# A change to a kernel

A Trainium2 kernel in raw Bass. Each change is traced through the code before it is run; then its result is given, and at the end why.

## The inputs

From the reference program:

~~~python
kernel_name = 'mk_audio_tower_d2_tok_audfeat256_r4_0c0dd4'
~~~

The reference program's inputs, by name, type and shape:

~~~text
x: float32 [64, 375, 16]
L0_tok_W: float32 [64, 256]
L0_tok_b: float32 [64]
L0_tok_gamma: float32 [64]
L0_tok_beta: float32 [64]
L0_attn_Wq: float32 [64, 64]
L0_attn_Wk: float32 [32, 64]
L0_attn_Wv: float32 [32, 64]
L0_attn_Wo: float32 [64, 64]
L0_ffn_gate_w: float32 [64, 8]
L0_ffn_gate_b: float32 [8]
L0_ffn_W1: float32 [8, 64, 128]
L0_ffn_b1: float32 [8, 128]
L0_ffn_W2: float32 [8, 128, 64]
L0_ffn_b2: float32 [8, 64]
L1_attn_x_mix: float32 [6, 64]
L1_attn_W_r: float32 [64, 64]
L1_attn_W_k: float32 [64, 64]
L1_attn_W_v: float32 [64, 64]
L1_attn_W_o: float32 [64, 64]
L1_attn_A_w: float32 [64, 64]
L1_attn_B_w: float32 [64, 64]
L1_attn_b_w: float32 [64]
L1_attn_A_a: float32 [64, 64]
L1_attn_B_a: float32 [64, 64]
L1_attn_b_a: float32 [64]
L1_attn_A_g: float32 [64, 128]
L1_attn_B_g: float32 [128, 64]
L1_attn_k_k: float32 [64]
L1_attn_k_a: float32 [64]
L1_attn_r_k: float32 [64]
L1_attn_gn_w: float32 [64]
L1_attn_gn_b: float32 [64]
L1_ffn_route_id: int32 [64]
L1_ffn_Wi: float32 [128, 64]
L1_ffn_bi: float32 [128]
L1_ffn_Wr: float32 [2, 16, 128, 128]
L1_ffn_br: float32 [2, 16, 128]
L1_ffn_Ws: float32 [2, 1, 128, 128]
L1_ffn_bs: float32 [2, 1, 128]
L1_ffn_Wo: float32 [64, 128]
L1_ffn_bo: float32 [64]
~~~

## The kernel

This version passes the check below. Parts that the changes do not touch are left out, as marked.

~~~python
import numpy as np
import concourse.bass as bass
from concourse import mybir
from contextlib import ExitStack
B, S_IN, F_IN = 64, 375, 16
PATCH, STRIDE, D = 16, 8, 64
T = (S_IN - PATCH) // STRIDE + 1
NH, NKV, HD = 8, 4, 8
E, HID = 8, 128
NR = 16
NL = 2
C = 4
PP = B // 2 // C
W = PP * T
LEVELS = (2, 4, 8, 16)
GT = 120
GROUPS_OF_TOKENS = W // GT
RT = 2 * GROUPS_OF_TOKENS
DECAY = -0.6065306597126334
SS_SCALE = 2.0 ** 20
NEG = -1.0e30
GROUPS = [
# ... lines 23 to 31 left out
COL, GROUP_OF, N_CONST = {}, {}, 0
GROUP_RANGE = []
for _g, _names in enumerate(GROUPS):
    _start = N_CONST
    for _n, _w in _names:
        COL[_n] = (N_CONST, _w)
        GROUP_OF[_n] = _g
        N_CONST += _w
    GROUP_RANGE.append((_start, N_CONST))
VECS = ["tok_b", "gamma", "beta", "b_w", "b_a", "k_k", "k_a", "r_k", "gn_w", "gn_b", "bi", "bo",
        "eps_ln", "eps_gn", "zero", "ten_ln2", "mix0", "mix1", "mix2", "mix3", "mix4", "mix5", "eidx", "shared",
        "cw_mid", "cw_low", "rb_mid", "rb_low", "feat0", "feat1", "tok0", "tok1", "tok", "early0", "early1"]
H_, N_ = 0, W
def slot(i):
    return i * W
QBD_, KX_, VD_ = 5 * W, 8 * W, 16 * W
PB_ = VD_ + PP * 2 * NKV * 18
PT_ = PB_ + 512
XT_ = PT_ + 512
CH = T + 1
M4_, L_, TT_, U_, Y_ = slot(11), slot(9), slot(3), slot(19), slot(3)
KR_ = slot(1)
X_, VT_, LT_, TB_, SA_ = ((slot(5), slot(7)), (slot(1), slot(17)), (slot(10), slot(15)),
                               (slot(5), slot(7)), (slot(5), slot(19)))
WG1_ = slot(19) + PP * D
ARENA = WG1_ + 2 * PP * 128
CW_ = slot(13) + 160
G_ = (slot(6), slot(17))
SEMS = """rb_steps r_steps g_steps cst0 cst1 cst2 cst3 cst4 cst_bf ids psum0 init oneka rb_split
r_id r_oh wsI wsum
tok_mm tok_y h0 ln_xc ln_sq ln_var ln_log ln_rs ln_out
q_mm q_mul q_sum q_bd k_mm k_mul k_sum kx v_mm vd s_mm s_max s_sub s_exp pt_mm pt_ev pv_mm o_rec att
attT_mm attT wo_mm h1
gate_mm g_sub g_exp cw cwT_mm c_hi c_r c_mid cwT b2_mm b2_add
hid_mm gelu y_mm cwb_mm cwb y_mul acc
delta xi xa xi_late rk_mm rk vw_mm vw aw_mm aw_aa aw_sg ab_mm ab g_hid g_sig gg_mm gg cs ep em kk0 kk_sq kk_mm kk_cl kk_ln kk_rs
kk bt0 bt tk kp kt kr1 krr krb bon0 bon_mm bon vt_mm vt vd_hi
m_mm m_ev lv1 tt1 ltb ttb lt32 sab x_mm x_ev t_mm t_ev u_mm u_ev y_mm2 y_ev z_mm z_ev w_mm sa o_mm o_ev
gn_a bonb gn_g ro_mm h3 f_mm f_relu r_mm r_relu fo_mm fo out_done""".split()
LNS = ["lt", "l1", "l2", "l3", "gn", "l4"]
SEMS += [f"x{c}" for c in range(C)] + [f"wg{l}_{c}" for l in range(NL) for c in range(C)]
LAG = 2
def schedule():
    order = []
    def stage(*steps):
        for name, i in steps:
            order.extend((name, i, c) for c in range(C))
    def norm(k):
        stage(("mean", k), ("var", k))
    stage(("tok", 0))
    norm(0)
    norm(1)
    stage(("q", 0), ("k", 0), ("v", 0), ("s", 0), ("e", 0))
    units = [(i, c) for i in range(PP) for c in range(C)]
    for n in range(len(units) + LAG):
        if n < len(units):
            i, c = units[n]
            order.append(("t", i, c))
            if i < PP - 1:
                order.append(("s", i + 1, c))
        if n >= LAG:
            i, c = units[n - LAG]
            order.append(("pv", i, c))
        if 1 <= n <= len(units):
            i, c = units[n - 1]
            if i < PP - 1:
                order.append(("e", i + 1, c))
    stage(("attT", 0), ("wo", 0))
    norm(2)
    stage(("gate", 0))
    order.append(("top2", 0, 0))
    stage(("hid", 0), ("hid", 1), ("cwT", 0), ("cw2", 0), ("b2", 0), ("cb", 0), ("y", 0))
    for i in range(1, E):
        stage(("cb", i))
        if i + 1 < E:
            stage(("hid", i + 1))
        stage(("y", i))
# ... lines 109 to 124 left out
ORDER = schedule()
COUNT = {}
for _name, _i, _c in ORDER:
    COUNT[_name, _i, _c] = 1 + sum(1 for key in COUNT if key[0] == _name)
def audio_tower(nc, xT, consts, masks_bf, route, wr, out):
    fp32, bf16, i32 = mybir.dt.float32, mybir.dt.bfloat16, mybir.dt.int32
    ALU, ACT, AX = mybir.AluOpType, mybir.ActivationFunctionType, mybir.AxisListType
    ctx = ExitStack()
    with ctx:
        def sb(name, shape, dt):
            return ctx.enter_context(nc.sbuf_tensor(name, shape, dt))
        sem = {n: ctx.enter_context(nc.semaphore(n)) for n in SEMS}
        K = sb("K", [128, N_CONST], fp32)
        KB = sb("KB", [128, 128 + T + E * 128], bf16)
# ... lines 139 to 145 left out
        smax = sb("smax", [128, C, NH], fp32)
        orec = sb("orec", [128, C, NH], fp32)
        oneka = sb("oneka", [128, 1], fp32)
        PS = ctx.enter_context(nc.psum_tensor("PS", [128, 2 * C, 512], fp32))
        def k(name, lo=0, hi=None, p0=0, p1=128):
            o, w = COL[name]
            return K[p0:p1, o + lo:o + (w if hi is None else hi)]
        def vec(name):
            o = COL["vecs"][0] + VECS.index(name)
            return K[:, o:o + 1]
        def a(c, off, n=W, p0=0, p1=128):
            return arena[p0:p1, c, off:off + n]
        def pair(ap, t=T):
            return ap.rearrange("q (p t) -> q p t", t=t)
        def bank(c, b, n=W, lo=0, p0=0, p1=128):
            return PS[p0:p1, 2 * c + b, lo:lo + n]
        def both(c, n=W):
            return PS[:, 2 * c:2 * c + 2, 0:n]
        def over_pairs(ap, n=PP):
            return ap.unsqueeze(1).broadcast_to([ap.shape[0], n, ap.shape[1]])
        def half(c, off, j, lo, n, rows=T):
            return arena[64 * j:64 * j + rows, c, off + lo:off + lo + n]
        def halves(ap):
            return ap.rearrange("q (b w) -> q b w", b=2)
        def to_bank(c, b, n, j, i, rows):
            return PS[64 * j:64 * j + rows, 2 * c + b, n * i:n * i + n]
        def kr(c):
            return a(c, KR_, 2 * W).rearrange("q (p u t) -> q p u t", u=2, t=T)
        def m2(c):
            return a(c, M4_, 4 * W).rearrange("q (p u t) -> q p u t", u=4, t=T)[:, :, 2, :]
        def values_of(c, hh):
            vd = a(c, VD_, PP * 2 * NKV * 18, 64 * hh, 64 * hh + 64)
            to = vd.rearrange("q (p j g u) -> q p j g u", j=2, g=NKV, u=18)[:, :, :, :, 9 * hh:9 * hh + HD]
            ones = vd.rearrange("q (r u) -> q r u", u=18)[:, :, 9 * hh + HD]
            both_seqs = bank(c, 0, 512, 0, 64 * hh, 64 * hh + 64).rearrange("q (p j g d) -> q p j g d", j=2, g=NKV, d=HD)
            return to, ones, [both_seqs[:, :, j] for j in range(2)]
        def gate(r, n=C * RT * E):
            return a(0, slot(14) + C * RT * E * r, n)
        def part_bf(c, i):
            return a(c, slot(i), W // 2).bitcast(bf16)
        rtmp = a(0, ARENA - 4 * B, 4 * B, 0, 1).rearrange("q (r b) -> q r b", b=B)
        identb, maskb, selb = KB[:, 0:128], KB[:, 128:128 + T], KB[:, 128 + T:]
        LN_EXP = "natural_log_exp_and_others"
        NORM_SLOTS = {p: (slot(2), slot(3)) for p in LNS}
# ... lines 190 to 192 left out
        def _(sp):
            def load_consts(g):
                lo, hi = GROUP_RANGE[g]
                sp.dma_start(K[:, lo:hi], consts[:, lo:hi]).then_inc(sem[f"cst{g}"], 16)
            load_consts(0)
            for c in range(C):
                sp.dma_start(a(c, XT_, 2 * PP * CH), xT[:, c, :]).then_inc(sem[f"x{c}"], 16)
            sp.dma_start(rid[:], route[0:1, :]).then_inc(sem["ids"], 16)
            sp.dma_start(ridb[:], route[0:1, :].broadcast_to([3 * (NR + 1), B])).then_inc(sem["ids"], 16)
            load_consts(1)
            sp.dma_start(KB[:], masks_bf).then_inc(sem["cst_bf"], 16)
            for g in (4, 2, 3):
                load_consts(g)
            sp.wait_ge(sem["r_id"], 1)
            for l in range(NL):
                for c in range(C):
                    if l == 1:
                        sp.wait_ge(sem["h1"], c + 1)
                    for j in range(2):
                        for i in range(PP):
                            b = 32 * j + PP * c + i
                            e = sp.value_load(ride[0:1, b:b + 1], min_val=0, max_val=NR)
                            n = PP * j + i
                            dst = WG0[:, 2 * PP * c + n, :] if l == 0 else a(c, WG1_ + 128 * n, 128)
                            sp.dma_start(dst, wr[:, bass.ds(e * 128 + l * (NR + 1) * 128, 128)]).then_inc(
                                sem[f"wg{l}_{c}"], 16)
            for c in range(C):
                sp.wait_ge(sem["fo"], c + 1)
                sp.dma_start(out[:, c * W:(c + 1) * W], a(c, slot(6))).then_inc(sem["out_done"], 16)
            sp.wait_ge(sem["out_done"], 16 * C)
        @block.gpsimd
        def _(pool):
            g = nc.gpsimd
            for c in range(C):
                g.memset(a(c, QBD_, 3 * W), 0.0)
                g.memset(a(c, PB_, 512), 1.0)
                g.memset(a(c, VD_, PP * 2 * NKV * 18), 0.0).then_inc(sem["init"], 1)
            def shared_plus_identity():
                pool.wait_ge(sem["cst4"], 16)
                pool.wait_ge(sem["cst1"], 16)
                for l in range(NL):
                    ws = k("Ws", 128 * l, 128 * l + 128)
                    g.tensor_tensor(ws, ws, k("identf"), ALU.add).then_inc(sem["wsI"], 1)
            def add_shared(l, c):
                pool.wait_ge(sem["wsI"], l + 1)
                pool.wait_ge(sem[f"wg{l}_{c}"], 16 * 2 * PP)
                w = WG0[:, 2 * PP * c:2 * PP * (c + 1), :] if l == 0 else a(c, WG1_, 2 * PP * 128).rearrange(
                    "q (b n) -> q b n", n=128)
                shared = k("Ws", 128 * l, 128 * l + 128).unsqueeze(1).broadcast_to([128, 2 * PP, 128])
                g.tensor_tensor(w, w, shared, ALU.add).then_inc(sem["wsum"], 1)
            for name, i, c in ORDER:
                n = COUNT[name, i, c]
                if name == "q":
                    pool.wait_ge(sem["q_mul"], n)
                    g.tensor_tensor(a(c, slot(2)), a(c, slot(2)), a(c, slot(3)), ALU.add).then_inc(sem["q_sum"], 1)
                elif name == "k":
                    pool.wait_ge(sem["k_mul"], n)
                    g.tensor_tensor(a(c, slot(4)), a(c, slot(4)), a(c, PT_), ALU.add).then_inc(sem["k_sum"], 1)
                elif name == "s":
                    pool.wait_ge(sem["k_sum"], COUNT["k", 0, c])
                    g.tensor_tensor(a(c, KX_ + i * W).rearrange("q (h t) -> q h t", t=T),
                                    a(c, slot(4) + i * T, T).unsqueeze(1).broadcast_to([128, NH, T]),
                                    k("headmask").unsqueeze(2).broadcast_to([128, NH, T]), ALU.mult).then_inc(sem["kx"], 1)
                    if (i, c) == (PP - 1, C - 1):
                        shared_plus_identity()
                        for cc in range(C):
                            add_shared(0, cc)
                elif name == "y":
                    pool.wait_ge(sem["y_mul"], n)
                    if i:
                        pool.wait_ge(sem["acc"], COUNT["y", i - 1, c])
                    g.tensor_tensor(a(c, H_), a(c, H_), a(c, slot(3 + i % 2)), ALU.add).then_inc(sem["acc"], 1)
                elif name == "mixes":
                    pool.wait_ge(sem["xa"], n)
# ... lines 267 to 274 left out
                elif name == "m":
# ... lines 276 to 283 left out
                    tt2 = a(c, TT_ + 2 * p0 * T, W).rearrange("q (p t) -> q p t", t=2 * T)
                    g.tensor_tensor(tt2, tt2, over_pairs(k("eye2"), PP // 2), ALU.add).then_inc(sem["tt1"], 1)
                elif name == "lx" and i == 0:
                    add_shared(1, c)
# ... lines 288 to 291 left out
        def _(act):
            s = nc.scalar
            loaded = [None]
            def tables(name):
                if loaded[0] != name:
                    s.preload_act_table_set(name)
                    loaded[0] = name
            tables(LN_EXP)
            act.wait_ge(sem["cst0"], 16)
            for name, i, c in ORDER:
# ... lines 302 to 305 left out
                elif name == "mean":
                    sq = NORM_SLOTS[LNS[i]][1]
                    act.wait_ge(sem["ln_xc"], n)
                    s.activation(a(c, sq), bank(c, 0), ACT.Square).then_inc(sem["ln_sq"], 1)
                elif name == "var":
                    sq = NORM_SLOTS[LNS[i]][1]
                    tables(LN_EXP)
                    act.wait_ge(sem["ln_var"], n)
                    s.activation(a(c, sq), bank(c, 1), ACT.Ln,
                                 bias=vec("eps_gn" if LNS[i] == "gn" else "eps_ln")).then_inc(sem["ln_log"], 1)
                    act.wait_ge(sem["ln_log"], n)
                    s.activation(a(c, sq), a(c, sq), ACT.Exp, scale=-0.5).then_inc(sem["ln_rs"], 1)
                elif name == "q":
                    if c == 0:
                        act.wait_ge(sem["init"], C)
                    act.wait_ge(sem["q_sum"], n)
                    for j in range(2):
                        r0, r1 = 64 * j, 64 * j + 64
                        qb = a(c, QBD_, PP * 128, r0, r1).rearrange("q (p t) -> q p t", t=128)
                        last = s.copy(qb[:, :, 64 * j:64 * j + T], pair(a(c, slot(2), W, r0, r1)))
                    last.then_inc(sem["q_bd"], 1)
                elif name == "v":
                    act.wait_ge(sem["v_mm"], n)
                    to, ones, source = values_of(c, 1)
                    s.copy(ones, vec("tok")[64:128, :].broadcast_to([64, PP * 2 * NKV]))
                    for j in range(2):
                        last = s.activation(to[:, :, j], source[j], ACT.Copy, scale=vec("tok")[64:128, :])
                    last.then_inc(sem["vd_hi"], 1)
                elif name == "e":
                    pb = a(c, PB_, 512).rearrange("q (h t) -> q h t", t=64)[:, :, 0:T]
                    tables(LN_EXP)
                    act.wait_ge(sem["s_sub"], COUNT["s", i, c])
                    s.activation(pb, pb, ACT.Exp).then_inc(sem["s_exp"], 1)
                elif name == "t":
                    act.wait_ge(sem["pt_mm"], n)
                    s.copy(a(c, PT_, 512).rearrange("q (r t) -> q r t", t=64)[:, :, 0:T],
                           bank(c, 1, 512).rearrange("q (r t) -> q r t", t=64)[:, :, 0:T]).then_inc(sem["pt_ev"], 1)
                elif name == "attT":
                    act.wait_ge(sem["attT_mm"], n)
                    s.copy(a(c, slot(4)), bank(c, 0)).then_inc(sem["attT"], 1)
                elif name == "top2":
                    tables(LN_EXP)
                    act.wait_ge(sem["g_sub"], n)
                    s.activation(gate(0), gate(0), ACT.Exp).then_inc(sem["g_exp"], 1)
                elif name == "cwT":
                    act.wait_ge(sem["cwT_mm"], n)
                    s.copy(part_bf(c, 10), bank(c, 1)).then_inc(sem["c_hi"], 1)
                elif name == "cw2":
                    act.wait_ge(sem["c_r"], n)
                    s.copy(part_bf(c, 11), a(c, slot(5))).then_inc(sem["c_mid"], 1)
                elif name == "hid":
                    tables("gelu_and_others")
# ... lines 358 to 360 left out
                elif name == "cb":
                    act.wait_ge(sem["cwb_mm"], n)
                    s.copy(a(c, slot(8 + i % 2)), bank(c, 1)).then_inc(sem["cwb"], 1)
                elif name == "mixes":
                    act.wait_ge(sem["delta"], n)
# ... lines 366 to 368 left out
                elif name == "rk":
                    act.wait_ge(sem["rk_mm"], n)
                    s.copy(halves(a(c, slot(9), 2 * W)), both(c)).then_inc(sem["rk"], 1)
                elif name == "vw":
                    tables("sigmoid_and_others")
# ... lines 374 to 386 left out
                elif name == "gh":
                    tables("sigmoid_and_others")
                    act.wait_ge(sem["g_hid"], n)
                    s.activation(halves(a(c, slot(16), 2 * W)), both(c), ACT.Sigmoid).then_inc(sem["g_sig"], 1)
                elif name == "gg":
                    act.wait_ge(sem["gg_mm"], n)
                    s.copy(a(c, slot(16)), bank(c, 0)).then_inc(sem["gg"], 1)
                elif name == "kk":
                    tables(LN_EXP)
# ... lines 396 to 404 left out
                elif name == "kb":
                    act.wait_ge(sem["kk"], n)
                    s.copy(kr(c)[:, :, 0, 0:1], pair(a(c, slot(3)))[:, :, 0:1]).then_inc(sem["krb"], 1)
                elif name == "m":
                    act.wait_ge(sem["m_ev"], n)
# ... lines 410 to 442 left out
                elif name == "o":
                    act.wait_ge(sem["o_mm"], n)
                    s.copy(a(c, slot(9)), bank(c, 0)).then_inc(sem["o_ev"], 1)
                elif name == "f":
                    act.wait_ge(sem["f_mm"], n)
                    s.activation(halves(a(c, slot(2), 2 * W)), both(c), ACT.Relu, bias=vec("bi")).then_inc(sem["f_relu"], 1)
                elif name == "r":
                    act.wait_ge(sem["r_mm"], n)
                    s.activation(halves(a(c, slot(4 if i == 0 else 2), 2 * W)), both(c), ACT.Relu).then_inc(
                        sem["r_relu"], 1)
        @block.vector
        def _(dve):
# ... lines 455 to 458 left out
            dve.wait_ge(sem["cst0"], 16)
            v.tensor_scalar(oneka[:], vec("k_a"), -1.0, 1.0, ALU.mult, ALU.add).then_inc(sem["oneka"], 1)
            def route_ids():
                rows = 3 * (NR + 1)
                dve.wait_ge(sem["ids"], 32)
                v.tensor_scalar(rtmp[:, 0, :], rid[:], 0.0, None, ALU.is_ge).then_inc(sem["r_steps"], 1)
                v.tensor_scalar(rtmp[:, 1, :], rid[:], float(NR - 1), None, ALU.is_le).then_inc(sem["r_steps"], 1)
                v.tensor_scalar(rtmp[:, 2, :], rid[:], float(-NR), None, ALU.add).then_inc(sem["r_steps"], 1)
                v.tensor_scalar(oneh[:], ridb[:], vec("eidx")[0:rows, :], vec("shared")[0:rows, :],
                                ALU.is_equal, ALU.max).then_inc(sem["r_oh"], 1)
                dve.wait_ge(sem["r_steps"], 2)
                v.tensor_tensor(rtmp[:, 3, :], rtmp[:, 0, :], rtmp[:, 1, :], ALU.mult).then_inc(sem["r_steps"], 1)
                dve.wait_ge(sem["r_steps"], 4)
                v.tensor_tensor(rtmp[:, 0, :], rtmp[:, 3, :], rtmp[:, 2, :], ALU.mult).then_inc(sem["r_steps"], 1)
                dve.wait_ge(sem["r_steps"], 5)
                v.tensor_scalar(ride[:], rtmp[:, 0, :], float(NR), None, ALU.add).then_inc(sem["r_id"], 1)
            def split_biases():
                rows = 3 * (NR + 1)
# ... lines 477 to 481 left out
                v.scalar_tensor_tensor(out=rb, in0=hi, scalar=vec("rb_mid")[0:rows, :], in1=rb, op0=ALU.mult,
                                       op1=ALU.add).then_inc(sem["rb_steps"], 1)
                dve.wait_ge(sem["rb_steps"], 2)
                v.tensor_copy(hi, rb).then_inc(sem["rb_steps"], 1)
                dve.wait_ge(sem["rb_steps"], 3)
                v.scalar_tensor_tensor(out=out_, in0=hi, scalar=vec("rb_low")[0:rows, :], in1=rb, op0=ALU.mult,
                                       op1=ALU.add).then_inc(sem["rb_split"], 1)
            route_ids()
            small = RT * E
            for name, i, c in ORDER:
                n = COUNT[name, i, c]
                if name == "var":
# ... lines 494 to 497 left out
                    if LNS[i] == "lt":
                        dve.wait_ge(sem["ln_out"], n)
                        v.tensor_scalar(a(c, H_), a(c, dst), vec("gamma"), vec("beta"), ALU.mult,
                                        ALU.add).then_inc(sem["h0"], 1)
                    if LNS[i] == "gn":
                        dve.wait_ge(sem["ln_out"], n)
                        dve.wait_ge(sem["bonb"], c + 1)
                        v.scalar_tensor_tensor(out=a(c, dst), in0=a(c, dst), scalar=vec("gn_w"), in1=a(c, slot(8)),
                                               op0=ALU.mult, op1=ALU.add).then_inc(sem["gn_a"], 1)
                    if LNS[i] == "l3":
                        d, x = pair(a(c, slot(2))), pair(a(c, N_))
                        dve.wait_ge(sem["ln_out"], n)
                        v.tensor_tensor(d[:, :, 1:T], x[:, :, 0:T - 1], x[:, :, 1:T], ALU.subtract)
                        v.tensor_scalar(d[:, :, 0:1], x[:, :, 0:1], -1.0, None, ALU.mult).then_inc(sem["delta"], 1)
                        dve.wait_ge(sem["delta"], c + 1)
                        for u in (0, 2, 3, 1):
                            last = v.scalar_tensor_tensor(out=a(c, slot(3 + u)), in0=a(c, slot(2)),
                                                          scalar=vec(f"mix{u}"), in1=a(c, N_), op0=ALU.mult, op1=ALU.add)
                            last.then_inc(sem["xi"], 1)
                elif name in ("q", "k"):
                    if c == 0:
                        dve.wait_ge(sem["cst1"], 16)
                    d0, d1 = (slot(2), slot(3)) if name == "q" else (slot(4), PT_)
                    dve.wait_ge(sem[f"{name}_mm"], n)
                    v.tensor_tensor(pair(a(c, d0)), pair(bank(c, 0)), over_pairs(k(f"cos{name}")), ALU.mult)
                    v.tensor_tensor(pair(a(c, d1)), pair(bank(c, 1)), over_pairs(k(f"sin{name}")),
                                    ALU.mult).then_inc(sem[f"{name}_mul"], 1)
                elif name == "v":
                    if c == 0:
                        dve.wait_ge(sem["init"], C)
                    dve.wait_ge(sem["v_mm"], n)
                    to, ones, source = values_of(c, 0)
                    v.tensor_copy(ones, vec("tok")[0:64, :].broadcast_to([64, PP * 2 * NKV]))
                    for j in range(2):
                        last = v.tensor_scalar(to[:, :, j], source[j], vec("tok")[0:64, :], None, ALU.mult)
                    last.then_inc(sem["vd"], 1)
                elif name == "s":
                    sc = bank(c, 0).rearrange("q (h t) -> q h t", t=T)
                    dve.wait_ge(sem["s_mm"], n)
                    v.tensor_reduce(smax[:, c, :], sc, AX.X, ALU.max).then_inc(sem["s_max"], 1)
                    dve.wait_ge(sem["s_max"], n)
                    v.tensor_tensor(a(c, PB_, 512).rearrange("q (h t) -> q h t", t=64)[:, :, 0:T], sc,
                                    smax[:, c, :].unsqueeze(2).broadcast_to([128, NH, T]),
                                    ALU.subtract).then_inc(sem["s_sub"], 1)
                elif name == "pv":
                    o = bank(c, 1, 512).rearrange("q (g u) -> q g u", g=NKV)[:, :, T:T + 18].rearrange(
                        "q g (h u) -> q g h u", u=HD + 1)
                    rec = orec[:, c, :].rearrange("q (g h) -> q g h", h=2).unsqueeze(3)
                    dve.wait_ge(sem["pv_mm"], n)
                    v.reciprocal(rec, o[:, :, :, HD:HD + 1]).then_inc(sem["o_rec"], 1)
                    dve.wait_ge(sem["o_rec"], n)
                    v.tensor_tensor(a(c, slot(2) + i * D, D).rearrange("q (g h d) -> q g h d", h=2, d=HD),
                                    o[:, :, :, 0:HD], rec.broadcast_to([128, NKV, 2, HD]), ALU.mult).then_inc(sem["att"], 1)
                    if (i, c) == (PP // 2, 0):
                        split_biases()
                elif name == "wo":
                    dve.wait_ge(sem["wo_mm"], n)
                    v.tensor_tensor(a(c, H_), a(c, H_), bank(c, 1), ALU.add).then_inc(sem["h1"], 1)
                elif name == "top2":
                    dve.wait_ge(sem["cst2"], 16)
                    dve.wait_ge(sem["gate_mm"], C)
                    steps = [0]
                    def step(instruction):
                        steps[0] += 1
                        instruction.then_inc(sem["g_steps"], 1)
                        dve.wait_ge(sem["g_steps"], steps[0])
                    def rows(r):
                        return gate(r).rearrange("q (r e) -> q r e", e=E)
                    def chunks(ap):
                        return ap.rearrange("q (c p e) -> q c p e", c=C, e=E)
                    def wide(ap):
                        return ap.unsqueeze(2).broadcast_to([128, C * RT, E])
# ... lines 570 to 576 left out
                    step(v.tensor_reduce(top, prob, AX.X, ALU.max))
                    v.tensor_tensor(prob, prob, wide(top), ALU.subtract).then_inc(sem["g_sub"], 1)
                    dve.wait_ge(sem["g_exp"], 1)
                    step(v.tensor_reduce(top, prob, AX.X, ALU.add))
# ... lines 581 to 593 left out
                        def thrice(r):
                            return gate(r)[:, cc * small:(cc + 1) * small].rearrange(
                                "q (p e) -> q p e", e=E).unsqueeze(2).broadcast_to([128, RT, 3, E])
                        v.tensor_tensor(a(cc, CW_, 3 * small).rearrange("q (p r e) -> q p r e", r=3, e=E), thrice(1),
                                        thrice(0), ALU.mult).then_inc(sem["cw"], 1)
                elif name == "cwT":
                    dve.wait_ge(sem["c_hi"], n)
                    v.scalar_tensor_tensor(out=a(c, slot(5)), in0=part_bf(c, 10), scalar=vec("cw_mid"), in1=bank(c, 1),
                                           op0=ALU.mult, op1=ALU.add).then_inc(sem["c_r"], 1)
                elif name == "cw2":
                    dve.wait_ge(sem["c_mid"], n)
                    v.scalar_tensor_tensor(out=part_bf(c, 12), in0=part_bf(c, 11), scalar=vec("cw_low"),
                                           in1=a(c, slot(5)), op0=ALU.mult, op1=ALU.add).then_inc(sem["cwT"], 1)
                elif name == "b2":
                    dve.wait_ge(sem["b2_mm"], n)
                    v.tensor_tensor(a(c, H_), a(c, H_), bank(c, 0), ALU.add).then_inc(sem["b2_add"], 1)
                elif name == "y":
                    dve.wait_ge(sem["y_mm"], n)
# ... lines 612 to 628 left out
                elif name == "gh":
                    dve.wait_ge(sem["ab"], n)
                    dve.wait_ge(sem["cs"], n)
                    v.tensor_scalar(a(c, slot(14)), a(c, slot(15)), vec("k_a"), oneka[:], ALU.mult,
                                    ALU.add).then_inc(sem["tk"], 1)
                    dve.wait_ge(sem["tk"], n)
                    v.tensor_tensor(a(c, slot(10)), a(c, slot(10)), a(c, slot(14)), ALU.mult).then_inc(sem["kp"], 1)
# ... lines 636 to 640 left out
                elif name == "kk":
                    dve.wait_ge(sem["kk_mm"], n)
                    v.tensor_scalar(a(c, slot(4)), bank(c, 1), float(D), 1e-24, ALU.mult,
                                    ALU.max).then_inc(sem["kk_cl"], 1)
                elif name == "kb":
                    dve.wait_ge(sem["em"], n)
# ... lines 647 to 652 left out
                    v.tensor_tensor(kr(c)[:, :, 0, 1:T], pair(a(c, slot(3)))[:, :, 1:T],
                                    pair(a(c, slot(13)))[:, :, 0:T - 1], ALU.mult).then_inc(sem["kr1"], 1)
                elif name == "bon":
                    dve.wait_ge(sem["bon_mm"], n)
# ... lines 657 to 669 left out
                elif name == "lx":
# ... lines 671 to 673 left out
                    v.tensor_tensor(x.rearrange("q j (p t) -> q j p t", t=T),
                                    pair(bank(c, 0)).unsqueeze(1).broadcast_to([128, 2, PP, T]),
                                    level.unsqueeze(2).broadcast_to([128, 2, PP, T]), ALU.mult).then_inc(sem["x_ev"], 1)
                elif name == "lt":
                    dve.wait_ge(sem["t_mm"], n)
                    if i < len(LEVELS) - 1:
                        tt = halves(a(c, TT_, 2 * W))
                        v.tensor_tensor(tt, tt, both(c), ALU.subtract).then_inc(sem["t_ev"], 1)
                    else:
                        tt = a(c, TT_, 2 * W).rearrange("q (p u t) -> q p u t", u=2, t=T)[:, :, 1, :]
                        v.tensor_tensor(tt, tt, pair(bank(c, 1)), ALU.subtract).then_inc(sem["t_ev"], 1)
                elif name == "w":
                    dve.wait_ge(sem["w_mm"], n)
                    v.tensor_tensor(a(c, Y_, 512), a(c, Y_, 512), bank(c, 1, 512), ALU.subtract).then_inc(sem["sa"], 1)
                    dve.wait_ge(sem["sa"], 2 * n - 1)
                    v.tensor_scalar(a(c, SA_[1], 512), a(c, Y_, 512), vec("tok1"), None, ALU.mult).then_inc(sem["sa"], 1)
                elif name == "ro":
                    dve.wait_ge(sem["ro_mm"], n)
                    v.tensor_tensor(a(c, H_), a(c, H_), bank(c, 0), ALU.add).then_inc(sem["h3"], 1)
                elif name == "fo":
                    dve.wait_ge(sem["fo_mm"], n)
                    v.scalar_tensor_tensor(out=a(c, slot(6)), in0=bank(c, 0), scalar=vec("bo"), in1=a(c, H_), op0=ALU.add,
                                           op1=ALU.add).then_inc(sem["fo"], 1)
        @block.tensor
        def _(pe):
            def mm(o, l, r, start=True, stop=True):
                return nc.tensor.matmul(o, l, r, start=start, stop=stop)
            def two_tiles(o, l, r, start=True, stop=True):
                for j in range(2):
                    last = mm(o[64 * j:64 * j + 64], l[:, 64 * j:64 * j + 64], r, start=start, stop=stop)
                return last
            def m4(c, p, u):
                return a(c, M4_ + (4 * p + u) * T, T)
            def tt(c, p, u):
                return a(c, TT_ + (2 * p + u) * T, T)
            pairs = [(i, j) for i in range(PP) for j in range(2)]
            pe.wait_ge(sem["psum0"], 1)
            pe.wait_ge(sem["cst0"], 16)
            for name, i, c in ORDER:
                n = COUNT[name, i, c]
                if name == "tok":
                    pe.wait_ge(sem[f"x{c}"], 16)
                    xt = a(c, XT_, 2 * PP * CH).rearrange("q (j p t) -> q j p t", j=2, t=CH)
                    for j in range(2):
                        mm(bank(c, 0, W, 0, 64 * j, 64 * j + 64), k("tokA"), xt[:, j, :, 0:T], stop=False)
                        last = mm(bank(c, 0, W, 0, 64 * j, 64 * j + 64), k("tokB"), xt[:, j, :, 1:T + 1], start=False)
                    last.then_inc(sem["tok_mm"], 1)
                elif name == "mean":
                    ready = {"lt": ("tok_y", c + 1), "l1": ("h0", c + 1), "l2": ("h1", c + 1),
                             "l3": ("acc", COUNT["y", E - 1, c]), "gn": ("o_ev", c + 1), "l4": ("h3", c + 1)}[LNS[i]]
                    pe.wait_ge(sem[ready[0]], ready[1])
                    src = slot(9) if LNS[i] == "gn" else H_
                    two_tiles(bank(c, 0), k("cent"), a(c, src)).then_inc(sem["ln_xc"], 1)
                elif name == "var":
                    pe.wait_ge(sem["ln_sq"], COUNT["mean", i, c])
                    two_tiles(bank(c, 1), k("mean"), a(c, NORM_SLOTS[LNS[i]][1])).then_inc(sem["ln_var"], 1)
                elif name == "q":
                    if c == 0:
                        pe.wait_ge(sem["cst1"], 16)
                    pe.wait_ge(sem["ln_out"], COUNT["var", 1, c])
                    two_tiles(bank(c, 0), k("wq"), a(c, N_))
                    two_tiles(bank(c, 1), k("wqr"), a(c, N_)).then_inc(sem["q_mm"], 1)
                elif name == "k":
                    pe.wait_ge(sem["q_mul"], n)
                    two_tiles(bank(c, 0), k("wk"), a(c, N_))
                    two_tiles(bank(c, 1), k("wkr"), a(c, N_)).then_inc(sem["k_mm"], 1)
                elif name == "v":
                    pe.wait_ge(sem["k_mul"], n)
                    for p in range(PP):
                        for hh in range(2):
                            last = mm(PS[64 * hh:64 * hh + T, 2 * c, 64 * p:64 * p + 64], a(c, N_ + p * T, T), k("wv"))
                    last.then_inc(sem["v_mm"], 1)
                elif name == "s":
                    pe.wait_ge(sem["kx"], n)
                    if i == 0:
                        if c == 0:
                            pe.wait_ge(sem["cst_bf"], 16)
                        pe.wait_ge(sem["vd_hi"], c + 1)
                        pe.wait_ge(sem["q_bd"], c + 1)
                        pe.wait_ge(sem["vd"], c + 1)
                    else:
                        pe.wait_ge(sem["s_sub"], COUNT["s", i - 1, c])
                    two_tiles(bank(c, 0).rearrange("q (h t) -> q h t", t=T), identb,
                              maskb.unsqueeze(1).broadcast_to([128, NH, T]), stop=False)
                    two_tiles(bank(c, 0), a(c, QBD_ + 128 * i, 128), a(c, KX_ + i * W), start=False).then_inc(sem["s_mm"], 1)
                elif name == "t":
                    pe.wait_ge(sem["s_exp"], COUNT["e", i, c])
                    if i:
                        pe.wait_ge(sem["att"], COUNT["pv", i - 1, c])
                    for g in range(NKV):
                        last = nc.tensor.transpose(bank(c, 1, 128, 128 * g), a(c, PB_ + 128 * g, 128), k("identf"))
                    last.then_inc(sem["pt_mm"], 1)
                elif name == "pv":
                    pe.wait_ge(sem["pt_ev"], COUNT["t", i, c])
                    for g in range(NKV):
                        for j in range(2):
                            last = mm(bank(c, 1, 18, 128 * g + T, 64 * j, 64 * j + T),
                                      a(c, PT_ + 128 * g + 64 * j, T, 0, 64 + T),
                                      a(c, VD_ + ((i * 2 + j) * NKV + g) * 18, 18, 0, 64 + T))
                    last.then_inc(sem["pv_mm"], 1)
                elif name == "attT":
                    pe.wait_ge(sem["att"], COUNT["pv", PP - 1, c])
                    for p, j in pairs:
                        last = mm(bank(c, 0, T, p * T, 64 * j, 64 * j + 64), a(c, slot(2) + p * D, D),
                                  k("identf", 64 * j, 64 * j + T))
                    last.then_inc(sem["attT_mm"], 1)
                elif name == "wo":
                    pe.wait_ge(sem["attT"], n)
                    two_tiles(bank(c, 1), k("wo"), a(c, slot(4))).then_inc(sem["wo_mm"], 1)
                elif name == "gate":
                    if c == 0:
# ... lines 785 to 797 left out
                elif name == "b2":
                    pe.wait_ge(sem["c_r"], n)
                    two_tiles(bank(c, 0), k("b2"), a(c, slot(5))).then_inc(sem["b2_mm"], 1)
                elif name == "hid":
                    if i == 0:
# ... lines 803 to 811 left out
                elif name == "cb":
                    if i == 0:
                        pe.wait_ge(sem["cwT"], n)
                    else:
                        pe.wait_ge(sem["cwb"], COUNT["cb", i - 1, c])
                    two_tiles(bank(c, 1), selb[:, i * 128:i * 128 + 128], part_bf(c, 12)).then_inc(sem["cwb_mm"], 1)
                elif name == "y":
                    if i == 0:
# ... lines 820 to 827 left out
                elif name == "rk":
# ... lines 829 to 831 left out
                    two_tiles(bank(c, 0), k("Wr"), a(c, slot(3)))
                    two_tiles(bank(c, 1), k("Wk"), a(c, slot(5))).then_inc(sem["rk_mm"], 1)
                elif name == "vw":
                    pe.wait_ge(sem["rk"], n)
                    two_tiles(bank(c, 0), k("Wvf"), a(c, slot(6)))
                    two_tiles(bank(c, 1), k("Aw"), a(c, slot(4))).then_inc(sem["vw_mm"], 1)
                elif name == "aw":
                    pe.wait_ge(sem["xi_late"], n)
                    pe.wait_ge(sem["vw"], n)
                    two_tiles(bank(c, 0), k("Aa"), a(c, slot(7)))
                    two_tiles(bank(c, 1), k("Bw"), a(c, slot(12))).then_inc(sem["aw_mm"], 1)
                elif name == "ab":
                    pe.wait_ge(sem["aw_aa"], n)
                    two_tiles(bank(c, 0), k("Ba"), a(c, slot(13))).then_inc(sem["ab_mm"], 1)
                elif name == "gh":
                    pe.wait_ge(sem["ab"], n)
# ... lines 848 to 977 left out
def shape_constants():
# ... lines 979 to 983 left out
    cos = np.tile(np.cos(emb).T, (2 * NH, 1)).astype(np.float32)
    sin = np.tile(np.sin(emb).T, (2 * NH, 1)).astype(np.float32)
    sign = np.tile(np.where(np.arange(HD) < HD // 2, -1.0, 1.0), 2 * NH)[:, None].astype(np.float32)
    sc = np.float32(1.0 / np.sqrt(HD))
# ... lines 988 to 995 left out
    z["desc"] = np.tile(float(E) - np.arange(E)[None, :], (128, 1))
    z["reset"] = np.tile((np.arange(W) % T != 0)[None, :], (128, 1))
# ... lines 998 to 1013 left out
def kernel(**inputs):
# ... lines 1015 to 1020 left out
    def bd(m):
        o = np.zeros((128, 2 * m.shape[1]), np.float32)
        o[:64, :m.shape[1]] = m
        o[64:, m.shape[1]:] = m
        return o
    def dup(m):
        return np.concatenate([m, m], 0)
# ... lines 1028 to 1031 left out
    cst.update(
        tokA=wt[:, :128].T, tokB=wt[:, 128:].T, wq=bd(wq.T), wqr=bd(wq[rot].T), wk=bd(wk.T), wkr=bd(wk[rot].T),
        wv=bd(inp["L0_attn_Wv"].T), wo=bd(inp["L0_attn_Wo"].T), gw=bd(inp["L0_ffn_gate_w"]),
        gb=np.tile(inp["L0_ffn_gate_b"][None], (128, 1)), b1=inp["L0_ffn_b1"].T,
# ... lines 1036 to 1063 left out
    row = np.arange(128)
# ... lines 1065 to 1071 left out
        for n, rows in (("feat", D), ("tok", T), ("early", 32)):
# ... lines 1073 to 1087 left out
    args = [nc.dram_tensor(n, v.shape, _mybir.dt.from_np(v.dtype), kind="ExternalInput").ap() for n, v in arrays.items()]
    args.append(nc.dram_tensor("out", (128, C * W), _mybir.dt.float32, kind="ExternalOutput").ap())
# ... lines 1090 to 1094 left out
~~~

## The check

Each version is built for the chip and then run in the instruction-level simulator with its race detector on. The run must end, and the outputs must be finite and agree with the reference within bounds. A version can fail by a data race, a semaphore race, a deadlock, NaN or inf, wrong values, a read of memory that it has not written, or a refusal by the build. The simulator fills memory that was never written with NaN and refuses most reads of bytes that still belong to an earlier tile.

## Change 1, to the kernel above

~~~diff
--- before.py
+++ after.py
@@ -44,11 +44,13 @@
 H_, N_ = 0, W
 def slot(i):
     return i * W
-QBD_, KX_, VD_ = 5 * W, 8 * W, 16 * W
+Q_, KX_, VD_ = 5 * W, 8 * W, 16 * W
 PB_ = VD_ + PP * 2 * NKV * 18
 PT_ = PB_ + 512
 XT_ = PT_ + 512
 CH = T + 1
+HG = NH // 2
+PT_COL, PV_COL = HG * T, HG * T + 256
 M4_, L_, TT_, U_, Y_ = slot(11), slot(9), slot(3), slot(19), slot(3)
 KR_ = slot(1)
 X_, VT_, LT_, TB_, SA_ = ((slot(5), slot(7)), (slot(1), slot(17)), (slot(10), slot(15)),
@@ -60,7 +62,7 @@
 SEMS = """rb_steps r_steps g_steps cst0 cst1 cst2 cst3 cst4 cst_bf ids psum0 init oneka rb_split
 r_id r_oh wsI wsum
 tok_mm tok_y h0 ln_xc ln_sq ln_var ln_log ln_rs ln_out
-q_mm q_mul q_sum q_bd k_mm k_mul k_sum kx v_mm vd s_mm s_max s_sub s_exp pt_mm pt_ev pv_mm o_rec att
+q_mm q_mul q_sum k_mm k_mul k_sum kx v_mm vd s_mm s_max s_sub s_exp pt_mm pt_ev pv_mm o_rec att
 attT_mm attT wo_mm h1
 gate_mm g_sub g_exp cw cwT_mm c_hi c_r c_mid cwT b2_mm b2_add
 hid_mm gelu y_mm cwb_mm cwb y_mul acc
@@ -224,7 +226,6 @@
         def _(pool):
             g = nc.gpsimd
             for c in range(C):
-                g.memset(a(c, QBD_, 3 * W), 0.0)
                 g.memset(a(c, PB_, 512), 1.0)
                 g.memset(a(c, VD_, PP * 2 * NKV * 18), 0.0).then_inc(sem["init"], 1)
             def shared_plus_identity():
@@ -244,7 +245,7 @@
                 n = COUNT[name, i, c]
                 if name == "q":
                     pool.wait_ge(sem["q_mul"], n)
-                    g.tensor_tensor(a(c, slot(2)), a(c, slot(2)), a(c, slot(3)), ALU.add).then_inc(sem["q_sum"], 1)
+                    g.tensor_tensor(a(c, Q_), a(c, Q_), a(c, slot(3)), ALU.add).then_inc(sem["q_sum"], 1)
                 elif name == "k":
                     pool.wait_ge(sem["k_mul"], n)
                     g.tensor_tensor(a(c, slot(4)), a(c, slot(4)), a(c, PT_), ALU.add).then_inc(sem["k_sum"], 1)
@@ -315,16 +316,9 @@
                                  bias=vec("eps_gn" if LNS[i] == "gn" else "eps_ln")).then_inc(sem["ln_log"], 1)
                     act.wait_ge(sem["ln_log"], n)
                     s.activation(a(c, sq), a(c, sq), ACT.Exp, scale=-0.5).then_inc(sem["ln_rs"], 1)
-                elif name == "q":
+                elif name == "v":
                     if c == 0:
                         act.wait_ge(sem["init"], C)
-                    act.wait_ge(sem["q_sum"], n)
-                    for j in range(2):
-                        r0, r1 = 64 * j, 64 * j + 64
-                        qb = a(c, QBD_, PP * 128, r0, r1).rearrange("q (p t) -> q p t", t=128)
-                        last = s.copy(qb[:, :, 64 * j:64 * j + T], pair(a(c, slot(2), W, r0, r1)))
-                    last.then_inc(sem["q_bd"], 1)
-                elif name == "v":
                     act.wait_ge(sem["v_mm"], n)
                     to, ones, source = values_of(c, 1)
                     s.copy(ones, vec("tok")[64:128, :].broadcast_to([64, PP * 2 * NKV]))
@@ -338,8 +332,11 @@
                     s.activation(pb, pb, ACT.Exp).then_inc(sem["s_exp"], 1)
                 elif name == "t":
                     act.wait_ge(sem["pt_mm"], n)
-                    s.copy(a(c, PT_, 512).rearrange("q (r t) -> q r t", t=64)[:, :, 0:T],
-                           bank(c, 1, 512).rearrange("q (r t) -> q r t", t=64)[:, :, 0:T]).then_inc(sem["pt_ev"], 1)
+                    if i:
+                        act.wait_ge(sem["pv_mm"], COUNT["pv", i - 1, c])
+                    s.copy(a(c, PT_, 512).rearrange("q (b r t) -> q b r t", b=2, t=64)[:, :, :, 0:T],
+                           PS[:, 2 * c:2 * c + 2, PT_COL:PT_COL + 256].rearrange("q b (r t) -> q b r t", t=64)[:, :, :, 0:T]
+                           ).then_inc(sem["pt_ev"], 1)
                 elif name == "attT":
                     act.wait_ge(sem["attT_mm"], n)
                     s.copy(a(c, slot(4)), bank(c, 0)).then_inc(sem["attT"], 1)
@@ -517,7 +514,7 @@
                 elif name in ("q", "k"):
                     if c == 0:
                         dve.wait_ge(sem["cst1"], 16)
-                    d0, d1 = (slot(2), slot(3)) if name == "q" else (slot(4), PT_)
+                    d0, d1 = (Q_, slot(3)) if name == "q" else (slot(4), PT_)
                     dve.wait_ge(sem[f"{name}_mm"], n)
                     v.tensor_tensor(pair(a(c, d0)), pair(bank(c, 0)), over_pairs(k(f"cos{name}")), ALU.mult)
                     v.tensor_tensor(pair(a(c, d1)), pair(bank(c, 1)), over_pairs(k(f"sin{name}")),
@@ -532,16 +529,15 @@
                         last = v.tensor_scalar(to[:, :, j], source[j], vec("tok")[0:64, :], None, ALU.mult)
                     last.then_inc(sem["vd"], 1)
                 elif name == "s":
-                    sc = bank(c, 0).rearrange("q (h t) -> q h t", t=T)
+                    sc = both(c, HG * T).rearrange("q j (h t) -> q j h t", t=T)
+                    mx = smax[:, c, :].rearrange("q (j h) -> q j h", h=HG)
                     dve.wait_ge(sem["s_mm"], n)
-                    v.tensor_reduce(smax[:, c, :], sc, AX.X, ALU.max).then_inc(sem["s_max"], 1)
+                    v.tensor_reduce(mx, sc, AX.X, ALU.max).then_inc(sem["s_max"], 1)
                     dve.wait_ge(sem["s_max"], n)
-                    v.tensor_tensor(a(c, PB_, 512).rearrange("q (h t) -> q h t", t=64)[:, :, 0:T], sc,
-                                    smax[:, c, :].unsqueeze(2).broadcast_to([128, NH, T]),
-                                    ALU.subtract).then_inc(sem["s_sub"], 1)
+                    v.tensor_tensor(a(c, PB_, 512).rearrange("q (j h t) -> q j h t", j=2, t=64)[:, :, :, 0:T], sc,
+                                    mx.unsqueeze(3).broadcast_to([128, 2, HG, T]), ALU.subtract).then_inc(sem["s_sub"], 1)
                 elif name == "pv":
-                    o = bank(c, 1, 512).rearrange("q (g u) -> q g u", g=NKV)[:, :, T:T + 18].rearrange(
-                        "q g (h u) -> q g h u", u=HD + 1)
+                    o = bank(c, i % 2, NKV * 18, PV_COL).rearrange("q (g h u) -> q g h u", h=2, u=HD + 1)
                     rec = orec[:, c, :].rearrange("q (g h) -> q g h", h=2).unsqueeze(3)
                     dve.wait_ge(sem["pv_mm"], n)
                     v.reciprocal(rec, o[:, :, :, HD:HD + 1]).then_inc(sem["o_rec"], 1)
@@ -707,6 +703,7 @@
             def tt(c, p, u):
                 return a(c, TT_ + (2 * p + u) * T, T)
             pairs = [(i, j) for i in range(PP) for j in range(2)]
+            quads = [(row, col) for row in range(2) for col in range(2)]
             pe.wait_ge(sem["psum0"], 1)
             pe.wait_ge(sem["cst0"], 16)
             for name, i, c in ORDER:
@@ -749,26 +746,36 @@
                         if c == 0:
                             pe.wait_ge(sem["cst_bf"], 16)
                         pe.wait_ge(sem["vd_hi"], c + 1)
-                        pe.wait_ge(sem["q_bd"], c + 1)
+                        pe.wait_ge(sem["q_sum"], COUNT["q", 0, c])
                         pe.wait_ge(sem["vd"], c + 1)
                     else:
                         pe.wait_ge(sem["s_sub"], COUNT["s", i - 1, c])
-                    two_tiles(bank(c, 0).rearrange("q (h t) -> q h t", t=T), identb,
-                              maskb.unsqueeze(1).broadcast_to([128, NH, T]), stop=False)
-                    two_tiles(bank(c, 0), a(c, QBD_ + 128 * i, 128), a(c, KX_ + i * W), start=False).then_inc(sem["s_mm"], 1)
+                    for j, h in quads:
+                        rows = 64 * j, 64 * j + 64
+                        mm(PS[64 * h:64 * h + 64, 2 * c + j, 0:HG * T].rearrange("q (h t) -> q h t", t=T),
+                           identb[rows[0]:rows[1], rows[0]:rows[1]],
+                           maskb[rows[0]:rows[1], :].unsqueeze(1).broadcast_to([64, HG, T]), stop=False)
+                    for j, h in quads:
+                        rows = 64 * j, 64 * j + 64
+                        last = mm(PS[64 * h:64 * h + T, 2 * c + j, 0:HG * T], a(c, Q_ + i * T, T, *rows),
+                                  a(c, KX_ + i * W + HG * T * h, HG * T, *rows), start=False)
+                    last.then_inc(sem["s_mm"], 1)
                 elif name == "t":
                     pe.wait_ge(sem["s_exp"], COUNT["e", i, c])
                     if i:
-                        pe.wait_ge(sem["att"], COUNT["pv", i - 1, c])
+                        pe.wait_ge(sem["pt_ev"], COUNT["t", i - 1, c])
                     for g in range(NKV):
-                        last = nc.tensor.transpose(bank(c, 1, 128, 128 * g), a(c, PB_ + 128 * g, 128), k("identf"))
+                        last = nc.tensor.transpose(bank(c, g // 2, 128, PT_COL + 128 * (g % 2)), a(c, PB_ + 128 * g, 128),
+                                                   k("identf"))
                     last.then_inc(sem["pt_mm"], 1)
                 elif name == "pv":
                     pe.wait_ge(sem["pt_ev"], COUNT["t", i, c])
+                    if i >= 2:
+                        pe.wait_ge(sem["att"], COUNT["pv", i - 2, c])
                     for g in range(NKV):
                         for j in range(2):
-                            last = mm(bank(c, 1, 18, 128 * g + T, 64 * j, 64 * j + T),
-                                      a(c, PT_ + 128 * g + 64 * j, T, 0, 64 + T),
+                            last = mm(bank(c, i % 2, 18, PV_COL + 18 * g, 64 * j, 64 * j + T),
+                                      a(c, PT_ + 256 * j + 128 * (g % 2) + 64 * (g // 2), T, 0, 64 + T),
                                       a(c, VD_ + ((i * 2 + j) * NKV + g) * 18, 18, 0, 64 + T))
                     last.then_inc(sem["pv_mm"], 1)
                 elif name == "attT":
~~~

### Trace

1. Hunks in order.
 - Constants: `QBD_` becomes `Q_ = 5*W`; `HG = 4`, `PT_COL = 180` and `PV_COL = 436` are new (T = 45, W = 360, PP = 8).
 - SEMS: `q_bd` goes.
 - Pool: the QBD memset goes; `q` now sums into `Q_`.
 - ACT: the `q` branch goes; the `init` wait moves to `v`; `t` gains a `pv_mm` wait and copies from banks 2c and 2c+1, columns 180..436.
 - DVE: `q` writes `Q_`; `s` reads both banks, columns 0..180; `pv` reads bank `i % 2`, columns 436..508.
 - PE: `s` becomes eight 64-row matmuls over two banks; `t` writes both banks and waits on `pt_ev`; `pv` writes bank `i % 2` and waits on `att` of i-2.

2. Semaphores. The only printed wait on `q_bd` was in PE `s`; it is now `q_sum >= COUNT["q",0,c]`. `q_sum` counts on Pool in c order, after the add into `Q_`, so PE reads finished data. ACT `v` at c = 0 still waits for `init` = 4 before it writes VD. DVE `v` does the same and precedes DVE's write of PB. No wait is left without its increments.

3. Arena. `Q_` is 1800..2160 and KX starts at 2880. `att` fills 720..1232, which touches slot(3) only from i = 5, long after `q_sum` read it. `Q_` needs no memset, because DVE writes all 360 columns on 128 partitions. The old block zeros are no longer needed, since contraction is over one 64-row half.

4. Does the score layout hold? `quads` visits (0,0), (0,1), (1,0), (1,1). For (j,h), rows 64j..64j+64 contract Q of sequence j with KX columns 180h..180h+180, giving heads 4h..4h+3. The output is partitions 64h..64h+45, bank 2c+j, columns 0..180. Each mask matmul covers 64 partitions with start; the QK matmul has start=False on the same quadrants. No other start comes between them in that bank and quadrant, so the accumulation holds. Row tile 0 writes only bank 0 and row tile 64 only bank 1, so the row-tile collision the Trainium skill's PSUM page describes does not arise within `s`.

5. Indices of P. `s_sub` stores PB[64h+q, 256j + 64hh + k]. Transpose g has j = g//2 and hh = 2(g%2)+parity; it lands in bank j, block g%2, partition 64·parity+k, column 64h+q. ACT packs PT_ as 256j + 128(g%2) + 64h. For KV group g, head//2 = 2h + block, so h = g//2 and block = g%2. The `pv` operand `PT_ + 256*j + 128*(g % 2) + 64*(g // 2)` agrees for g = 0, 2 and 3 alike. VD is unchanged and its parity rows match. The operands have at most three free dimensions and each output stays within its bank (508 < 512).

6. Byte reuse, trips i = 0, 1, 2, 7.
 - `s(i+1)` overwrites columns 0..180 after `s_sub(i)`, which covers DVE's reads.
 - `t(i)` overwrites 180..436 after `pt_ev(i-1)`.
 - `pv(2)` overwrites bank 0's 436..508 after `att(0)`; `pv(7)` overwrites bank 1's after `att(5)`.
 - PT_ is overwritten only after `pv_mm(i-1)`.
 - PB is rewritten after `s_mm(i+1)`, which PE completes after `t(i)`.
 By bytes, every reuse is ordered.

7. Are accesses ordered by bank too? The schedule at unit n = 0 emits ("t",0,0) and then ("s",1,0). PE's `s(1,0)` waits for `kx`, which needs only `k_sum`, and for `s_sub(0,0)`, which was already needed by `s_exp(0,0)` before `t`. Neither depends on `pt_ev(0,0)`. So PE goes straight from the transposes to the mask matmuls, writing banks 0 and 1, all four quadrants. ACT, released by `pt_mm`, reads `PS[:, 2*c:2*c+2, 180:436]`, the same two banks and quadrants. No semaphore separates these. Before the change `s` used bank 0 and `t` used bank 1, so this pair was disjoint.

8. The columns differ, but the Trainium skill's PSUM page states that a different address in the same bank and quadrant still collides, and that the hardware raises an error instead of arbitrating. ACT's copy covers 2·4·45 = 360 elements, and eight matmuls of 180 columns follow on PE, so overlap is natural unless `kx(1,0)` is late. Trips i = 1..6 have the same pair: `t(i,c)` followed at once by `s(i+1,c)`. The suspicion holds on the printed lines.

9. A second pair: `t(i,c)` used to wait for `att(i-1,c)` and now waits for `pt_ev(i-1,c)`. The unit of `pv(i-1,c)` is n = 4i+c-2, only two units earlier. DVE may still be reading `o` from bank (i-1)%2 while the transposes write both banks. `s_exp(i)` does not help, because DVE ran `s_sub(i)` at n = 4(i-1)+c, before `pv(i-1,c)`. This is also unordered by bank. `pv(i)` alternates banks, but `t` and `s` do not.

10. Who writes partitions 45..63 and 109..127 of columns 436..508? `pv` outputs `64*j:64*j+T` only. The transposes stop at 436, scores at 180, and the norms and q/k at 360. `v` has T rows and only bank 0. Formerly `o` lay inside the transposed blocks, where PB's 1.0 padding filled those rows. Now they hold whatever preceded, presumably the work behind `psum0`, whose lines are left out. `v.reciprocal(rec, o[...])` reads all 128 partitions. Were the value 0, rec would be inf and 0·inf NaN in `att`; `attT` contracts 128 partitions against `identf`, so NaN·0 would spread to every column. Were it nonzero and finite, the rows would be harmless. The printed lines do not decide the value.

11. The tail. `attT` writes bank 0 after `att(7)`; DVE is in order, so `att(6)` in bank 0 is complete, and `pt_ev(7)` precedes `pv(7)`. `wo` writes bank 1 after `attT`. That closes.

12. Weighing. Index arithmetic, byte reuse and semaphores close. Two problems stay open: PE writing a bank that ACT or DVE is reading with nothing to order them, first possible at `s(1,0)` against the copy of `t(0,0)`; and unwritten padding rows feeding a reciprocal, first met at `pv(0,0)`, dependent on an unseen fill value. The bank conflict comes earlier and rests on printed lines. The forecast is a failure by PSUM bank conflict, with NaN as the next likeliest. A pass would need the conflict to go unreported and the fill to be nonzero.

Verdict before the run: it fails with a data race (chance of passing: 30 in 100).

### Result

The version failed with a data race.

~~~text
PsumBankConflict: PSUM bank conflict (core 0): Activation READ(PS) and the earlier DVE READ(PS) both use PSUM bank 0, partitions 0-31, and nothing orders them: the earlier instruction is DVE instruction #65 and engine Activation is only synchronized with DVE instructions through #64.
Prior Instruction I-3122 : DVE TensorReduce wait:S[s_mm]>=5 out=[dt.float32@smax_set:[[32, 128], [1, 8]]] in=[dt.float32@PS_set:[[4096, 128], [512, 2], [45, 4], [1, 45]]] op=AluOpType.max axis=AxisListType.X  update:S[s_max]++1
Current Instruction I-2370 : ACT TensorCopy wait:S[pt_mm]>=1 out=[dt.float32@arena_set+7424:[[37600, 128], [64, 8], [1, 45]]] in=[dt.float32@PS_set+180:[[4096, 128], [512, 2], [64, 4], [1, 45]]]  update:S[pt_ev]++1
~~~

## Trying a fix

Step 7 found it: `s_mm>=5` is `s(1,0)` and `pt_mm>=1` is the copy of `t(0,0)`; DVE #65 reads what step 7's matmuls wrote. PE must wait for `pt_ev`. Step 9's pair and `pv(i)` against `s_sub(i+1)` need mending too, and step 10's rows may.

~~~diff
--- before.py
+++ after.py
@@ -335,7 +335,5 @@
                     if i:
                         act.wait_ge(sem["pv_mm"], COUNT["pv", i - 1, c])
-                    s.copy(a(c, PT_, 512).rearrange("q (b r t) -> q b r t", b=2, t=64)[:, :, :, 0:T],
-                           PS[:, 2 * c:2 * c + 2, PT_COL:PT_COL + 256].rearrange("q b (r t) -> q b r t", t=64)[:, :, :, 0:T]
-                           ).then_inc(sem["pt_ev"], 1)
+                    s.copy(halves(a(c, PT_, 512)), PS[:, 2 * c:2 * c + 2, PT_COL:PT_COL + 256]).then_inc(sem["pt_ev"], 1)
                 elif name == "attT":
                     act.wait_ge(sem["attT_mm"], n)
@@ -751,4 +749,5 @@
                     else:
                         pe.wait_ge(sem["s_sub"], COUNT["s", i - 1, c])
+                        pe.wait_ge(sem["pt_ev"], COUNT["t", i - 1, c])
                     for j, h in quads:
                         rows = 64 * j, 64 * j + 64
@@ -764,5 +763,5 @@
                     pe.wait_ge(sem["s_exp"], COUNT["e", i, c])
                     if i:
-                        pe.wait_ge(sem["pt_ev"], COUNT["t", i - 1, c])
+                        pe.wait_ge(sem["att"], COUNT["pv", i - 1, c])
                     for g in range(NKV):
                         last = nc.tensor.transpose(bank(c, g // 2, 128, PT_COL + 128 * (g % 2)), a(c, PB_ + 128 * g, 128),
@@ -771,10 +770,12 @@
                 elif name == "pv":
                     pe.wait_ge(sem["pt_ev"], COUNT["t", i, c])
+                    if i < PP - 1:
+                        pe.wait_ge(sem["s_sub"], COUNT["s", i + 1, c])
                     if i >= 2:
                         pe.wait_ge(sem["att"], COUNT["pv", i - 2, c])
                     for g in range(NKV):
                         for j in range(2):
-                            last = mm(bank(c, i % 2, 18, PV_COL + 18 * g, 64 * j, 64 * j + T),
-                                      a(c, PT_ + 256 * j + 128 * (g % 2) + 64 * (g // 2), T, 0, 64 + T),
+                            last = mm(bank(c, i % 2, 18, PV_COL + 18 * g, 64 * j, 64 * j + 64),
+                                      a(c, PT_ + 256 * j + 128 * (g % 2) + 64 * (g // 2), 64, 0, 64 + T),
                                       a(c, VD_ + ((i * 2 + j) * NKV + g) * 18, 18, 0, 64 + T))
                     last.then_inc(sem["pv_mm"], 1)
~~~

Each chunk's bank users now run in one chain: `t`, its copy, `s` of the next trip, its subtraction, `pv`, `att`, then `t` again. Every added wait names an earlier entry of `ORDER`, so no cycle arises. Copying all 64 columns and giving `pv` 64 output rows fills the padding rows with finite quotients, likely with a denominator of at least one. The remaining risk is an unseen line or a build rule on the wider operands. Chance of passing: 85 in 100.

The patched version passed the check.

The patched version passes, so the added waits satisfy the check's bank rule; it was not run on a chip. The patch cures the fault. It gives up the score matmuls of `s(i+1,c)` beside the copy of `t(i,c)`, `pv(i,c)` beside the subtraction of `s(i+1,c)`, and transposes beside reads of `o`; the `i >= 2` wait on `att` is now implied. The hunks were not tested singly, and whether step 10's rows need mending rests on the left-out `psum0` lines. That the new quotients in those rows are finite rests on the values of `maskb` and `tok`, which the left-out lines fill.

## Why change 1 failed

The deciding rule is in the message and on the Trainium skill's PSUM page: two engines on one bank and quadrant collide even when both only read, ScalarE-read with VectorE-read included, and colliding readers mostly get wrong data. Before the change `sc` lay in `bank(c, 0)` and the copy read `bank(c, 1)`, which kept the pair apart. On a chip the two reads would collide if they overlap in time; this was not run.

The trace in hindsight. Steps 7 and 8 decided it: `s(1,0)` never waits for `pt_ev(0,0)`. They named PE's write against ACT's read; the message names DVE's read for the same `s(1,0)`, and the missing order is the same.

Step 9's pair is not in the message, which names one conflict. The patched version orders it by making `t(i)` wait for `att(i-1)`. The trace did not list `pv(i)` writing a bank while DVE reads it for `s(i+1)`; the patched version orders that too, through `s_sub`.

Step 10 stays open as to the fill value. The patched version no longer depends on it, since `pv` now writes all 64 rows of each half.

To carry over. When a change puts tiles that different engines use into one PSUM bank, check every pair of engines touching the same bank and 32-partition quadrant, read against read included, for a semaphore path; disjoint columns do not protect them.
